# A change to a kernel

A Trainium2 kernel in Tile. Each change is traced through the code before it is run; then its result is given, and at the end why.

## The inputs

From the reference program:

~~~python
kernel_name = 'mk_conv_attn_hybrid_d2_conv_nhwc256_f6d5ab'
~~~

The reference program's inputs, by name, type and shape:

~~~text
x: float32 [4, 32, 32, 256]
L0_conv_ln1_g: float32 [256]
L0_conv_ln1_b: float32 [256]
L0_conv_w_in: float32 [256, 512]
L0_conv_b_in: float32 [512]
L0_conv_conv_w: float32 [3, 3, 1, 512]
L0_conv_conv_b: float32 [512]
L0_conv_w_x: float32 [512, 144]
L0_conv_w_dt: float32 [16, 512]
L0_conv_dt_bias: float32 [512]
L0_conv_A_log: float32 [512, 64]
L0_conv_D_skip: float32 [512]
L0_conv_ln2_g: float32 [512]
L0_conv_ln2_b: float32 [512]
L0_conv_w_out: float32 [512, 256]
L0_conv_b_out: float32 [256]
L1_attn_W_qkv: float32 [256, 768]
L1_attn_b_qkv: float32 [768]
L1_attn_W_out: float32 [256, 256]
L1_attn_b_out: float32 [256]
L1_ffn_gate_w: float32 [256, 16]
L1_ffn_gate_b: float32 [16]
L1_ffn_w1: float32 [16, 256, 512]
L1_ffn_w2: float32 [16, 256, 512]
L1_ffn_w3: float32 [16, 512, 256]
~~~

## The kernel

This version passes the check below. Parts that the changes do not touch are left out, as marked.

~~~python
from contextlib import ExitStack
import concourse.bass as bass
import concourse.tile as tile
from concourse import mybir
from concourse.masks import make_identity, make_upper_triangular
from concourse._compat import with_exitstack
F32 = mybir.dt.float32
BF16 = mybir.dt.bfloat16
I32 = mybir.dt.int32
AF = mybir.ActivationFunctionType
ALU = mybir.AluOpType
AX = mybir.AxisListType
PSUM = bass.MemoryType.PSUM
P = 128
BANK = 512
# ... lines 16 to 18 left out
def over_last(ap, n):
    return ap.unsqueeze(2).to_broadcast([ap.shape[0], ap.shape[1], n])
@with_exitstack
def conv_ssm_attn_moe_kernel(ctx: ExitStack, tc: tile.TileContext, a: dict, out: bass.AP):
    nc = tc.nc
    x = a["x"]
    NB, HH, WW, C = x.shape
# ... lines 26 to 29 left out
    NE, _, HID = a["L1_ffn_w1"].shape
    NT = L // P
    NTA = NB * NT
    CK = C // P
    DK = DN // P
    HK = HID // P
    NHALF = L // BANK
    TPB = BANK // P
# ... lines 38 to 42 left out
    of = out.rearrange("b h w c -> (b h w) c")
    const = ctx.enter_context(tc.tile_pool(name="const", bufs=1))
# ... lines 45 to 48 left out
    ident = const.tile([P, P], F32, name="ident")
    make_identity(nc, ident)
# ... lines 51 to 83 left out
    def transposed(psum, src, n, evacuate, tag):
        for ck in range(CK):
            for half in range(n // TPB):
                ps = psum.tile([P, BANK], F32, name="ps_t", tag=tag)
                for j in range(TPB):
                    nc.tensor.transpose(
                        ps[:, j * P : (j + 1) * P],
                        src[:, half * TPB + j, ck * P : (ck + 1) * P],
                        ident,
                    )
                evacuate(ck, half, ps)
    def blk(i, n=BANK):
        return slice(i * n, (i + 1) * n)
    keep0 = ctx.enter_context(tc.tile_pool(name="keep0", bufs=1))
    w_o = keep0.tile([P, DK, C], F32, name="l0_conv_w_out_sb")
    b_o = keep0.tile([P, C], F32, name="l0_conv_b_out_row")
    with ExitStack() as l0:
        w0 = l0.enter_context(tc.tile_pool(name="w0", bufs=1))
        acts = l0.enter_context(tc.tile_pool(name="acts0", bufs=2))
        pre = l0.enter_context(tc.tile_pool(name="pre", bufs=1))
        scanp = l0.enter_context(tc.tile_pool(name="scan", bufs=2))
        ps_w = l0.enter_context(tc.tile_pool(name="ps_w", bufs=3, space=PSUM))
        ps_y = l0.enter_context(tc.tile_pool(name="ps_y", bufs=1, space=PSUM))
        dram0 = l0.enter_context(tc.tile_pool(name="dram0", bufs=3, space=bass.MemoryType.DRAM))
        def bank():
            return ps_w.tile([P, BANK], F32, name="ps", tag="ps")
        x_0 = pre.tile([P, NT, C], F32, name="x_0", tag="e")
        for g in range(NHALF):
            nc.sync.dma_start(out=x_0[:, blk(g, TPB), :], in_=rows(xf, 0)[:, blk(g, TPB), :])
        g1 = load_column("L0_conv_ln1_g", CK, w0)
        b1 = load_column("L0_conv_ln1_b", CK, w0)
        w_in = load_rows("L0_conv_w_in", CK, DN, w0)
        b_in = load_column("L0_conv_b_in", DK, w0)
        cw = w0.tile([P, DK, 9], F32, name="cw")
        with nc.allow_non_contiguous_dma(reason="small, once"):
            for m in range(DK):
                nc.scalar.dma_start(
                    out=cw[:, m, :],
                    in_=a["L0_conv_conv_w"][:, :, 0, m * P : (m + 1) * P].rearrange(
                        "i j p -> p (i j)"
                    ),
                )
        cb = load_column("L0_conv_conv_b", DK, w0)
        w_x = load_rows("L0_conv_w_x", DK, R + 2 * NS, w0)
        w_dt = w0.tile([R + 1, DN], F32, name="w_dt")
        nc.sync.dma_start(out=w_dt[:R, :], in_=a["L0_conv_w_dt"])
        nc.sync.dma_start(
            out=w_dt[R : R + 1, :], in_=a["L0_conv_dt_bias"].rearrange("(o d) -> o d", o=1)
        )
        dtr = w0.tile([R + 1, BANK], F32, name="dtr")
        nc.vector.memset(dtr, 1.0)
        A = load_rows("L0_conv_A_log", DK, NS, w0)
        nc.scalar.activation(A, A, AF.Exp)
        nc.vector.tensor_scalar(A, A, -1.0, None, ALU.mult)
        dsk = load_column("L0_conv_D_skip", DK, w0)
        g2 = load_column("L0_conv_ln2_g", DK, w0)
        b2 = load_column("L0_conv_ln2_b", DK, w0)
        nc.sync.dma_start(out=w_o, in_=a["L0_conv_w_out"].rearrange("(k p) n -> p k n", p=P))
        nc.scalar.dma_start(out=b_o, in_=a["L0_conv_b_out"].partition_broadcast(P))
        every = pre.tile([P, P], F32, name="every0", tag="dg", bufs=2)
        nc.vector.memset(every, 1.0)
        def centre(w, k, n, gain):
            for i in range(k):
                nc.vector.tensor_scalar(w[:, i, :], w[:, i, :], gain[:, i : i + 1], None, ALU.mult)
            ps = bank()
            for i in range(k):
                nc.tensor.matmul(ps[:, :n], every, w[:, i, :], start=(i == 0), stop=(i == k - 1))
            for i in range(k):
                nc.vector.scalar_tensor_tensor(
                    w[:, i, :], ps[:, :n], -1.0 / (k * P), w[:, i, :], ALU.mult, ALU.add
                )
        pbi = bank()
        for m in range(DK):
            for ck in range(CK):
                nc.tensor.matmul(
                    pbi[:, m : m + 1], w_in[:, ck, blk(m, P)], b1[:, ck : ck + 1],
                    start=(ck == 0), stop=(ck == CK - 1),
                )
        nc.vector.tensor_tensor(b_in, pbi[:, :DK], b_in, ALU.add)
        centre(w_in, CK, DN, g1)
        diag_d = w0.tile([P, DK, P], F32, name="diag_d")
        diags = dram.tile([DK, 3, P, 3 * P], F32, name="diags")
        pads = []
        for m in range(DK):
            pad = keep0.tile([P, HH + 2, WW + 2], F32, name=f"pad{m}")
            nc.gpsimd.memset(pad, 0.0)
# ... lines 170 to 187 stand in the diff
        def zero_diagonals(k):
            nc.sync.dma_start(
                out=diag_b[k].rearrange("n a b -> a n b"), in_=over_middle(zero, NS // 2)
            )
        units = [(b, seg) for b in range(NB) for seg in range(NHALF)]
        made = {}
        done = set()
        alone = True
        def take():
            if alone:
                made["bg"] = bank()
            else:
                made["bg"] = ps_w.tile([P, BANK], F32, name="bg", tag="bg", bufs=1)
            return made["bg"]
        def piece(gap, eng, cost, what, bank="", need=None):
            return gap, eng, cost, what, bank, need
        def variance(mv, src, n):
            st = pre.tile([P, 6], F32, name="st", bufs=2)
            nc.vector.bn_stats(st, src)
            nc.vector.bn_aggr(mv, st)
        def logs(rs, mv):
            nc.scalar.activation(rs, mv, AF.Ln, bias=eps5)
        def roots(rs, mv, n):
            nc.scalar.activation(rs, rs, AF.Exp, scale=-0.5)
            q = pre.tile([P, n], F32, name="rs_q", tag=f"rs_q{n}")
            v = pre.tile([P, n], F32, name="rs_v", tag=f"rs_v{n}")
            nc.gpsimd.tensor_scalar(v, mv, 1e-5, None, ALU.add)
            nc.gpsimd.tensor_tensor(q, rs, rs, ALU.mult)
            nc.gpsimd.tensor_tensor(q, q, v, ALU.mult)
            nc.gpsimd.tensor_scalar(q, q, -0.5, 1.5, ALU.mult, ALU.add)
            nc.gpsimd.tensor_tensor(rs, rs, q, ALU.mult)
        rs_h = w0.tile([P, NB, NT], F32, name="rs_h")
        def head_stats(b0, b1):
            n = (b1 - b0) * NT
            mv = pre.tile([P, n, 2], F32, name="mv_h", tag=f"mv_h{n}")
            for b in range(b0, b1):
                for i in range(NT):
                    t = x_0[:, i, :]
                    if b:
                        t = pre.tile([P, C], F32, name="xs", tag="xr", bufs=2)
                        nc.sync.dma_start(out=t, in_=rows(xf, b)[:, i, :])
                    variance(mv[:, (b - b0) * NT + i, :], t, C)
            rs = rs_h[:, b0:b1, :].rearrange("p b g -> p (b g)")
            logs(rs, mv[:, :, 1])
            roots(rs, mv[:, :, 1], n)
        def load_head(b, g):
            if b == 0:
                made["xt"] = x_0[:, blk(g, TPB), :]
                return
            t = pre.tile([P, TPB, C], F32, name="xt")
            nc.sync.dma_start(out=t, in_=rows(xf, b)[:, blk(g, TPB), :])
            made["xt"] = t
        def head(b, g, lo=0, hi=TPB):
            todo = [piece(1, "SP", 0, lambda: load_head(b, g))]
            def diagonal(i):
                t = pre.tile([P, P], F32, name="dg", tag="dg", bufs=2)
                i += g * TPB
                nc.scalar.activation(t, ident, AF.Copy, scale=rs_h[:, b, i : i + 1])
                i -= g * TPB
                made["dg", i] = t
            def turned(i, ck):
                if ck == 0:
                    take()
                nc.tensor.matmul(
                    made["bg"][:, blk(ck, P)], made["xt"][:, i, blk(ck, P)], made["dg", i],
                    start=True, stop=True,
                )
            def put(i):
                if i == lo:
                    made["xT"] = pre.tile([P, CK, BANK], F32, name="xT")
                nc.vector.tensor_copy(
                    made["xT"][:, :, blk(i, P)],
                    made["bg"][:, : CK * P].rearrange("p (k t) -> p k t", k=CK),
                )
            for i in range(lo, hi):
                todo.append(piece(6 if i == lo else 1, "ACT", 0.3, lambda i=i: diagonal(i)))
                for ck in range(CK):
                    todo.append(piece(
                        0 if ck else 2, "PE", 0.22, lambda i=i, ck=ck: turned(i, ck),
                        "" if ck else "take",
                    ))
                todo.append(piece(
                    2, "ACT" if on_scalar("xT") else "DVE", 0.42, lambda i=i: put(i), "free"
                ))
            def mult(m, ck):
                if ck == 0:
                    take()
                nc.tensor.matmul(
                    made["bg"][:, : (hi - lo) * P], w_in[:, ck, blk(m, P)],
                    made["xT"][:, ck, lo * P : hi * P], start=(ck == 0), stop=(ck == CK - 1),
                )
            def put_pad(m):
                pad = pads[m][:, 1 + g * ROWS + lo * RPT : 1 + g * ROWS + hi * RPT, 1 : 1 + WW]
                bg = made["bg"][:, : (hi - lo) * P].rearrange("p (h w) -> p h w", w=WW)
                if on_scalar("pad"):
                    nc.scalar.activation(pad, bg, AF.Identity, bias=b_in[:, m : m + 1])
                else:
                    nc.vector.tensor_scalar(pad, bg, b_in[:, m : m + 1], None, ALU.add)
            for m in range(DK):
                for ck in range(CK):
                    todo.append(piece(
                        1, "PE", 0.86, lambda m=m, ck=ck: mult(m, ck), "" if ck else "take"
                    ))
                todo.append(piece(
                    3, "ACT" if on_scalar("pad") else "DVE", 0.7, lambda m=m: put_pad(m), "free"
                ))
            return todo
        def conv(v):
            b, half = units[v]
            todo = []
            def taps(q):
                m, i = divmod(q, 3)
                t = pre.tile([P, 3, P], F32, name="dgc", bufs=3)
                if v == 0:
                    for j in range(3):
                        k = 3 * i + j
                        nc.vector.tensor_scalar(
                            t[:, j, :], ident, cw[:, m, k : k + 1], None, ALU.mult
                        )
                    nc.sync.dma_start(out=diags[m, i], in_=t.rearrange("p j c -> p (j c)"))
                else:
                    nc.sync.dma_start(out=t.rearrange("p j c -> p (j c)"), in_=diags[m, i])
                made["dgc", q] = t
            def tap(m, k):
                if k == 0:
                    take()
                i, j = divmod(k, 3)
                nc.tensor.matmul(
                    made["bg"].rearrange("p (h w) -> p h w", w=WW),
                    made["dgc", m * 3 + i][:, j, :],
# ... lines 318 to 320 left out
            def put(m):
# ... lines 322 to 324 left out
                if on_scalar("xg"):
                    nc.scalar.activation(xg, made["bg"], AF.Identity, bias=cb[:, m : m + 1])
                else:
                    nc.vector.tensor_scalar(xg, made["bg"], cb[:, m : m + 1], None, ALU.add)
# ... lines 329 to 334 left out
            for m in range(DK):
                for k in range(9):
# ... lines 337 to 340 left out
                    todo.append(piece(
                        2, "PE", 0.86, lambda m=m, k=k: tap(m, k), "" if k else "take"
                    ))
                todo.append(piece(
                    3, "ACT" if on_scalar("xg") else "DVE", 0.69, lambda m=m: put(m), "free"
# ... lines 346 to 348 left out
        def dt_bc(w, needs):
            todo = []
            def low(m):
                if m == 0:
                    take()
                nc.tensor.matmul(
                    made["bg"][:R, :], w_x[:, m, :R], made["xg", w][:, m, :],
                    start=(m == 0), stop=(m == DK - 1),
                )
            def put_low():
                nc.vector.tensor_copy(dtr[:R, :], made["bg"][:R, :])
            def bc(m):
                if m == 0:
                    take()
                nc.tensor.matmul(
                    made["bg"], w_x[:, m, R:], made["xg", w][:, m, :],
                    start=(m == 0), stop=(m == DK - 1),
                )
            def put_bc():
                t = pre.tile([P, BANK], F32, name="bct")
                nc.vector.tensor_copy(t, made["bg"])
# ... lines 370 to 378 left out
            def turn_bc():
                take()
                for j in range(TPB):
                    nc.tensor.transpose(
                        made["bg"][:, blk(j, P)], made["bct"][:, blk(j, P)], ident
                    )
            def put_b():
                t = acts.tile([P, TPB, NS], F32, name="bT")
                nc.vector.tensor_copy(
                    t, made["bg"].rearrange("p (j n) -> p j n", n=P)[:, :, :NS]
                )
                made["bT", w] = t
            for m in range(DK):
                todo.append(piece(
                    4 if m == 0 else 1, "PE", 0.86, lambda m=m: low(m), "" if m else "take",
                    ("xg", w),
                ))
            todo.append(piece(2, "DVE", 0.57, put_low, "free"))
            for m in range(DK):
                todo.append(piece(1, "PE", 0.86, lambda m=m: bc(m), "" if m else "take"))
            todo.append(piece(2, "DVE", 0.69, put_bc, "free"))
            parts = [todo]
            todo = []
            def dt_raw(m):
                take()
                nc.tensor.matmul(
                    made["bg"], w_dt[:, blk(m, P)], dtr, start=True, stop=True
                )
            def put_dt(m):
# ... lines 408 to 411 left out
                nc.vector.tensor_scalar(dt, made["bg"], 0.0, None, ALU.max)
                nc.vector.scalar_tensor_tensor(
                    made["e"][:, m, :], dt, -2.0, made["bg"], ALU.mult, ALU.add
# ... lines 415 to 444 left out
            def turn_dtx(m):
                take()
                for j in range(TPB):
                    nc.tensor.transpose(
                        made["bg"][:, blk(j, P)], made["e"][:, m, blk(j, P)], ident
                    )
            def put_dtx(m):
                (nc.scalar.copy if on_scalar("dtx") else nc.vector.tensor_copy)(
                    made["dtxT", w][:, :, blk(m, P)],
                    made["bg"].rearrange("p (j d) -> p j d", d=P),
                )
            for m in range(DK):
                todo.append(piece(1, "PE", 0.86, lambda m=m: dt_raw(m), "take"))
                todo.append(piece(2, "DVE", 1.4, lambda m=m: put_dt(m), "free"))
# ... lines 459 to 473 left out
            todo.append(piece(2, "PE", 0.44, turn_bc, "take"))
            todo.append(piece(2, "DVE", 0.4, put_b, "free"))
# ... lines 476 to 479 left out
            for m in range(DK):
                todo.append(piece(4 if m == 0 else 1, "PE", 0.44, lambda m=m: turn_dtx(m), "take"))
                todo.append(piece(
                    2, "ACT" if on_scalar("dtx") else "DVE", 0.69,
                    lambda m=m: (put_dtx(m), done.add(("dt", w)) if m == DK - 1 else None), "free",
                ))
            return parts + [todo]
        def after_stats(u):
            made["mv"] = pre.tile([P, TPB, 2], F32, name="mv")
            made["rs"] = pre.tile([P, TPB], F32, name="rs")
            todo = [
                piece(1, "DVE", 0.85, lambda j=j: variance(
# ... lines 492 to 500 left out
        def after(u, need):
# ... lines 502 to 508 left out
            def residual(j):
                nc.gpsimd.tensor_tensor(made["xr", j], made["xr", j], b_o, ALU.add)
            def turned(j):
                take()
                for m in range(DK):
                    nc.tensor.transpose(
                        made["bg"][:, blk(m, P)], made["ysb", u][:, j, blk(m, P)], ident
                    )
            def put(j):
                t = pre.tile([P, DK, P], F32, name="yT")
                (nc.scalar.copy if on_scalar("yT") else nc.vector.tensor_copy)(
                    t, made["bg"].rearrange("p (m t) -> p m t", m=DK)
                )
                made["yT"] = t
            def mult(j, m):
                if m == 0:
                    take()
                nc.tensor.matmul(
                    made["bg"][:, :C], made["yT"][:, m, :], w_o[:, m, :],
                    start=(m == 0), stop=(m == DK - 1),
                )
            def add(j):
                i = half * TPB + j
                nc.vector.scalar_tensor_tensor(
                    made["xr", j], made["bg"][:, :C], made["rs"][:, j : j + 1],
# ... lines 534 to 537 left out
            for j in range(TPB):
# ... lines 539 to 542 left out
                todo.append(piece(1, "PE", 0.44, lambda j=j: turned(j), "take"))
                todo.append(piece(
                    2, "ACT" if on_scalar("yT") else "DVE", 0.69, lambda j=j: put(j), "free"
                ))
                todo.append(piece(0, "POOL", 0.73, lambda j=j: residual(j)))
                for m in range(0, DK, 2):
                    todo.append(piece(
                        1, "PE", 0.88, lambda j=j, m=m: (mult(j, m), mult(j, m + 1)),
                        "" if m else "take", need if m == 0 else None,
                    ))
                todo.append(piece(3, "DVE", 0.42, lambda j=j: add(j), "free"))
            return parts + [todo]
        def matrices():
# ... lines 556 to 581 left out
            def sums(w, n, ck):
                if ck == 0:
                    take()
                nc.tensor.matmul(
                    made["bg"][:, :n], ones1, w[:, ck, :], start=(ck == 0), stop=(ck == CK - 1)
                )
            def off_columns(w, n, ck):
                nc.vector.scalar_tensor_tensor(
                    w[:, ck, :], made["bg"][:, :n], -1.0 / C, w[:, ck, :], ALU.mult, ALU.add
                )
            def rows_of(w, m):
                nc.vector.tensor_reduce(m, w.rearrange("p (s c) -> p s c", s=2), AX.X, ALU.add)
            def off_rows(w, m, s):
                nc.vector.scalar_tensor_tensor(
                    w[:, blk(s, C)], m[:, s : s + 1].to_broadcast([P, C]), -1.0 / C,
                    w[:, blk(s, C)], ALU.mult, ALU.add,
                )
            def turn_wv(m):
                if m == 0:
                    take()
                for ck in range(CK):
                    nc.tensor.transpose(
                        made["bg"][:, m * C + ck * P : m * C + (ck + 1) * P],
                        wv[:, ck, blk(m, P)], ident,
                    )
            def put(t):
                nc.vector.tensor_copy(t.rearrange("p k c -> p (k c)"), made["bg"])
            def mult_wv(ck):
                if ck == 0:
                    take()
                for m in range(CK):
                    nc.tensor.matmul(
                        made["bg"][:, blk(ck, C)], wvT[:, m, blk(ck, P)], wout[:, m, :],
                        start=(m == 0), stop=(m == CK - 1),
                    )
            def mult_bv():
                take()
                for m in range(CK):
                    nc.tensor.matmul(
                        made["bg"][:, :C], bvw[:, m, :], wout[:, m, :],
                        start=(m == 0), stop=(m == CK - 1),
                    )
            todo = [
                piece(1, "SP", 0, load),
                piece(1, "DVE", 0.2, lambda: nc.vector.memset(ones1, 1.0)),
            ]
            for w, n in ((wqk, 2 * C), (wv, C)):
                for ck in range(CK):
                    todo.append(piece(
                        8 if ck == 0 else 1, "PE", 0.88 * n / BANK,
                        lambda w=w, n=n, ck=ck: sums(w, n, ck), "" if ck else "take",
                    ))
                for ck in range(CK):
                    todo.append(piece(
                        1 if ck else 3, "DVE", 0.69,
                        lambda w=w, n=n, ck=ck: off_columns(w, n, ck), "free" if ck else "",
                    ))
            for w, m in ((wqk[:, 0, :], mean[:, 0, :]), (wqk[:, 1, :], mean[:, 1, :]), (bqk, bmean)):
                todo.append(piece(1, "DVE", 0.69, lambda w=w, m=m: rows_of(w, m)))
                for s in range(2):
                    todo.append(piece(1, "DVE", 0.42, lambda w=w, m=m, s=s: off_rows(w, m, s)))
            for m in range(CK):
                todo.append(piece(
                    1, "PE", 0.22, lambda m=m: turn_wv(m), "" if m else "take"
                ))
            todo.append(piece(3, "DVE", 0.69, lambda: put(wvT), "free"))
            for ck in range(CK):
                todo.append(piece(
                    1, "PE", 0.88, lambda ck=ck: mult_wv(ck), "" if ck else "take"
                ))
            todo.append(piece(3, "DVE", 0.69, lambda: put(wvo), "free"))
            todo.append(piece(
                1, "DVE", 0.3, lambda: nc.vector.tensor_copy(bvw, over_last(bv, P))
            ))
            todo.append(piece(2, "PE", 0.88, lambda: mult_bv(), "take"))
            todo.append(piece(
                3, "DVE", 0.42, lambda: nc.vector.tensor_copy(bvo, made["bg"][:, :C]), "free"
            ))
            todo.append(piece(
                2, "POOL", 0.73, lambda: nc.gpsimd.tensor_tensor(bout, bvo, bout, ALU.add)
            ))
            return todo
        def on_scalar(what):
            return not alone and what in (ODD if made["u"] % 2 else EVEN)
        def run(*lists):
            for todo in lists:
                for _, _, _, what, _, _ in todo:
                    what()
        head_stats(0, 1)
# ... lines 671 to 686 stand in the diff
            u, n = steps[s]
            t = scanp.tile([P, BANK], F32, name="cb_n", bufs=4)
            nc.sync.dma_start(out=t, in_=made["cd", u][n, :].partition_broadcast(P))
            made["c", s] = t
        def by_diagonal(s, j):
            u, n = steps[s]
            return j == 0 and (n % 2 == 0) and u > 0
        def fetch_diagonal(s):
            u, n = steps[s]
            t = scanp.tile([P, P], F32, name="dgb", bufs=3)
            nc.sync.dma_start(out=t, in_=diag_b[u % 2][n // 2])
            made["dgb", s] = t
        def scale(s, j):
            u, n = steps[s]
            if by_diagonal(s, j):
                return
            t = scanp.tile([P, DN], F32, name="bx", bufs=11)
            nc.scalar.activation(
                t, made["dtxT", u][:, j, :], AF.Copy, scale=made["bT", u][:, j, n : n + 1]
            )
            made["bx", s, j] = t
        def decay(s, m):
            u, n = steps[s]
            t = scanp.tile([P, BANK], F32, name="da", bufs=6)
            nc.scalar.activation(t, made["dt", u][:, m, :], AF.Exp, scale=A[:, m, n : n + 1])
            made["da", s, m] = t
        def turn(s, m):
            t = bank()
            for j in range(TPB):
                if by_diagonal(s, j):
                    nc.tensor.matmul(
                        t[:, blk(j, P)], made["dtxT", steps[s][0]][:, j, blk(m, P)],
                        made["dgb", s], start=True, stop=True,
                    )
                else:
                    nc.tensor.transpose(t[:, blk(j, P)], made["bx", s, j][:, blk(m, P)], ident)
            made["dbx", s, m] = t
        def scan(s, m):
            u, n = steps[s]
            b, seg = units[u]
            if m == 0:
                made["h", s] = scanp.tile([P, DK, BANK + 1], F32, name="h", bufs=4)
            if seg == 0 and n == 0 and m == 0:
                last[b] = acts.tile([P, NS, DK], F32, name="last", bufs=1)
            h = made["h", s]
            nc.vector.tensor_tensor_scan(
                h[:, m, 1:], made.pop(("da", s, m)), made.pop(("dbx", s, m)),
                0.0 if seg == 0 else last[b][:, n, m : m + 1],
                ALU.mult, ALU.add,
            )
            if m == DK - 1:
                nc.gpsimd.tensor_tensor(
                    h[:, :, :BANK], h[:, :, 1:], over_middle(made["c", s], DK), ALU.mult
                )
                if seg + 1 < NHALF:
                    with nc.allow_non_contiguous_dma(reason="one element a partition"):
                        nc.sync.dma_start(out=last[b][:, n, :], in_=h[:, :, BANK])
        def add_up(s, m):
            u, n = steps[s]
            if n == 0 and m == 0:
                made["y", u] = [
                    ps_y.tile([P, DN], F32, name=f"y{j}", tag=f"y{j}") for j in range(TPB)
                ]
            for j in range(TPB):
                nc.tensor.matmul(
                    made["y", u][j][:, blk(m, P)], made["h", s][:, m, blk(j, P)],
                    ident, is_transpose=True, start=n == 0 and m == 0,
                    stop=n == NS - 1 and m == DK - 1, skip_group_check=True,
                )
        def skip(u, m, j):
            nc.tensor.matmul(
                made["y", u][j][:, blk(m, P)], made["xg", u][:, m, blk(j, P)],
                diag_d[:, m, :], start=False, stop=False, skip_group_check=True,
            )
        def close_sum(u):
            t = keep0.tile([P, TPB, DN], F32, name="ysb")
            for j in range(TPB):
                eng = nc.scalar.copy if j % 2 else nc.vector.tensor_copy
                eng(t[:, j, :], made["y", u][j])
            made["ysb", u] = t
        def beside(u):
            n = len(units)
            v = u + 2
            made["u"] = u
            lists = [[([
                piece(1, "PE", 0.22, lambda m=m, j=j: skip(u, m, j))
                for m in range(DK) for j in range(TPB)
            ], SKIP)]]
            if v < n:
# ... lines 776 to 783 stand in the diff
                    lists.append([(conv(v), CONV1)])
                    if b + 1 < NB:
                        lists[-1].append((head(b + 1, 0), HEAD0))
            if v == n:
                lists.append([(matrices(), MATS)])
            if u > 0:
                lists.append([(after_stats(u - 1), STATS)])
            if u + 1 < n:
                lists.append(list(zip(dt_bc(u + 1, ("st", u - 1) if u > 0 else None), DT)))
            else:
                lists.append([([
                    piece(1, "ACT", 1.5, lambda: logs(made["rs"], made["mv"][:, :, 1]),
                          need=("st", u - 1)),
                    piece(1, "ACT", 0.2, lambda: roots_after(u - 1)),
                ], DT[2])])
            if u > 0:
                lists.append(list(zip(after(u - 1, ("rs", u - 1)), AFTER)))
            return [
                [(lo + (hi - lo) * i / len(part), *p)
                 for part, (lo, hi) in l for i, p in enumerate(part)]
                for l in lists
            ]
        ODD, EVEN = ("pad", "xg", "yT", "dtx", ), ("yT", )
        SKIP = (11, 24)
        HEAD1, CONV0 = (14, 85), (50, 236)
        CONV1, HEAD0 = (22, 176), (200, 240)
        STATS = (11, 69)
        DT = ((11, 38), (51, 64), (81, 93), (94, 184), (185, 240))
        AFTER = ((36, 132), (139, 229))
        MATS = (44, 245)
        SLOTS = NS * DK
        LAG = 9
        FIRST, MOST = 11, 1.0
        with tc.manual_schedule():
            alone = False
            n_all = len(steps) * DK
            for s in range(4):
                fetch(s)
            for k in range(8):
                scale(*divmod(k, DK))
            for k in range(4):
                decay(*divmod(k, DK))
            for k in range(3):
                turn(*divmod(k, DK))
            lists, free, free_at, holds = [], True, 0, None
            for k in range(n_all + LAG):
                u, at = divmod(k, SLOTS)
                if k + 8 < n_all:
                    scale(*divmod(k + 8, DK))
                if k + 4 < n_all:
                    decay(*divmod(k + 4, DK))
                if k < n_all:
                    scan(*divmod(k, DK))
                if k + 3 < n_all:
                    turn(*divmod(k + 3, DK))
                if k >= LAG:
                    add_up(*divmod(k - LAG, DK))
                if k in (4, 14):
                    zero_diagonals(1 if k == 4 else 0)
                if at % DK == 1 and k > DK and k // DK + 3 < len(steps):
                    fetch(k // DK + 3)
                    if by_diagonal(k // DK + 3, 0):
                        fetch_diagonal(k // DK + 3)
                if k >= LAG and at == LAG - 1 and u > 0:
                    close_sum(u - 1)
                if u == len(units):
                    continue
                if at == FIRST:
                    lists = beside(u)
                    ready = [k] * len(lists)
                if at < FIRST:
                    continue
                used = dict.fromkeys(("PE", "DVE", "ACT", "POOL", "SP", ""), 0.0)
                while True:
                    best = None
                    for i, l in enumerate(lists):
                        if not l or ready[i] + l[0][1] > k or l[0][0] > at and i != holds:
                            continue
                        when, _, eng, c, _, pb, need = l[0]
                        if need and need not in done:
                            continue
                        if pb == "take" and not (free and free_at < k):
# ... lines 866 to 873 left out
                    _, _, eng, c, what, pb, _ = lists[i].pop(0)
# ... lines 875 to 877 left out
                    if pb == "take":
                        free, holds = False, i
                    elif pb == "free":
                        free, free_at, holds = True, k, None
                assert at < SLOTS - 1 or not any(lists), [len(l) for l in lists]
# ... lines 883 to 897 left out
    before = l1.tile([P, P], F32, name="before_t")
# ... lines 899 to 927 left out
    with tc.tile_pool(name="wa", bufs=1) as wa, tc.tile_pool(name="att", bufs=1) as att, \
            tc.tile_pool(name="sm", bufs=2) as sm, \
            tc.tile_pool(name="ps_b", bufs=2, space=PSUM) as ps_b, \
# ... lines 931 to 943 left out
        def stat(on, kind, x, i, n=NT):
# ... lines 945 to 956 left out
        def turned(x, dst, half, put):
            for ck in range(CK):
                ps = ps_b.tile([P, BANK], F32, name="ps_t", tag="pt")
                for i in range(HT):
                    nc.tensor.transpose(ps[:, blk(i, P)], x(half * HT + i)[:, blk(ck, P)], ident)
# ... lines 962 to 965 left out
        def last_turn(j):
            ps = ps_b.tile([P, BANK], F32, name="ps_l", tag="pt")
            for m in range(DK):
                nc.tensor.transpose(ps[:, blk(m, P)], ysb[:, j, blk(m, P)], ident)
            last["yT", j] = sm.tile([P, BANK], F32, name="yT")
            nc.scalar.copy(last["yT", j], ps)
        def last_product(j):
# ... lines 973 to 975 left out
            for m in range(DK):
                nc.tensor.matmul(
                    last["po", j], last["yT", j][:, blk(m, P)], w_o[:, m, :],
                    start=(m == 0), stop=(m == DK - 1),
                )
        def last_sum(j):
            t = tbs[-1][:, TPB + j, :]
            nc.gpsimd.tensor_tensor(t, t, b_o, ALU.add)
# ... lines 984 to 1024 left out
        def k2(b, half):
# ... lines 1026 to 1041 left out
            for k, m in enumerate((on["ksq"], on["k2"])):
# ... lines 1043 to 1163 left out
        def turn_g(b):
            pg = batch[b]["pg"] = ps_b.tile([P, NT, NE], F32, name="pg", tag="pq", bufs=3)
            for i in range(NT):
                nc.tensor.transpose(pg[:, i, :], batch[b]["gT"][:, blk(i, P)], ident[:NE, :NE])
        def route(b):
# ... lines 1169 to 1174 left out
            nc.vector.tensor_tensor(pr, pr, over_last(m1, NE), ALU.subtract)
# ... lines 1176 to 1179 left out
            nc.vector.tensor_tensor(pr, pr, over_last(m1, NE), ALU.mult)
# ... lines 1181 to 1186 left out
            for k, top in enumerate((m1, m2)):
                nc.vector.tensor_reduce(top, rest, AX.X, ALU.max)
                nc.vector.tensor_tensor(cand, rest, over_last(top, NE), ALU.is_equal)
# ... lines 1190 to 1195 left out
                nc.vector.tensor_tensor(hot[k], cand, over_last(first, NE), ALU.is_equal)
# ... lines 1197 to 1213 left out
            for k, top in enumerate((m1, m2)):
# ... lines 1215 to 1218 left out
            run = sm.tile([P, NE, NT], F32, name="run")
            rflat = run.rearrange("p e g -> p (e g)")
# ... lines 1221 to 1223 left out
            if b == 0:
                nc.vector.tensor_copy(counts[b], run[:, :, NT - 1])
            else:
                nc.vector.tensor_tensor(counts[b], run[:, :, NT - 1], counts[b - 1], ALU.add)
# ... lines 1228 to 1230 left out
            if b > 0:
                nc.vector.tensor_tensor(run, run, over_last(counts[b - 1], NT), ALU.add)
            yield
            sf = sm.tile([P, 2, NT], F32, name="sf")
            for k in range(2):
                pick = sm.tile([P, NT, NE], F32, name="pick")
                nc.vector.tensor_tensor(pick, hot[k], run.rearrange("p e g -> p g e"), ALU.mult)
                nc.vector.tensor_reduce(sf[:, k, :], pick, AX.X, ALU.add)
                yield
            slot = sm.tile([P, 2, NT], I32, name="slot")
# ... lines 1241 to 1249 left out
            for k in range(2):
                nc.vector.tensor_tensor(
                    qh[:, k, gs, :], over_middle(places, NT), over_last(qb[:, k, :], BS),
# ... lines 1253 to 1401 left out
    with tc.tile_pool(name="rt", bufs=1) as rt, tc.tile_pool(name="rt2", bufs=3) as rt2, \
            tc.tile_pool(name="ps_r", bufs=1, space=PSUM) as ps_r:
# ... lines 1404 to 1426 left out
        nc.tensor.transpose(pe, ef, ident)
# ... lines 1428 to 1431 left out
        for k in range(2):
            for c in range(NTA // GC):
                gs = slice(c * GC, (c + 1) * GC)
                ih = rt2.tile([P, GC, NBLK], BF16, name="ih", bufs=2)
                nc.vector.tensor_tensor(
                    ih, over_middle(blocks_h, GC), over_last(bh[:, k, gs], NBLK), ALU.is_equal
                )
                both = rt2.tile([P, GC, 2, NBLK], BF16, name="both", bufs=2)
                nc.vector.tensor_tensor(
                    both[:, :, 0, :], ih, over_last(groups[:, gs], NBLK), ALU.mult
# ... lines 1442 to 1466 left out
    with tc.tile_pool(name="ffn", bufs=2) as ffn, \
            tc.tile_pool(name="ps_x", bufs=2, space=PSUM) as ps_x, \
            tc.tile_pool(name="ps_h", bufs=4, space=PSUM) as ps_h, \
            tc.tile_pool(name="ps_f", bufs=2, space=PSUM) as ps_f, \
            tc.manual_schedule():
        AHEAD = 4
        on = {}
# ... lines 1474 to 1497 left out
        def turn_rows(i):
            px = ps_x.tile([P, CK, BS], F32, name="px")
            for ck in range(CK):
                nc.tensor.transpose(px[:, ck, :], on["xb", i][:, blk(ck, P)], ident)
# ... lines 1502 to 1504 left out
        def hidden(i, h):
# ... lines 1506 to 1508 left out
            for j in range(2):
                for s, w in enumerate(("w1", "w2")):
# ... lines 1511 to 1555 left out
    with tc.tile_pool(name="fin", bufs=4) as fin:
# ... lines 1557 to 1597 left out
~~~

## The check

Each version is built for the chip and then run in the instruction-level simulator with its race detector on. The run must end, and the outputs must be finite and agree with the reference within bounds. A version can fail by a data race, a semaphore race, a deadlock, NaN or inf, wrong values, a read of memory that it has not written, or a refusal by the build. The simulator fills memory that was never written with NaN and refuses most reads of bytes that still belong to an earlier tile. Tile gives a tile its slot at its first write; tiles of one tag take their slots in the order in which the code first writes them, while other ready work may be reordered; a deadlock over slots is found when the kernel is built.

## Change 1, to the kernel above

~~~diff
--- before.py
+++ after.py
@@ -170,18 +170,49 @@
             pads.append(pad)
         def late_weights():
             b2w = pre.tile([P, DK, P], F32, name="b2w", tag="e")
-            nc.vector.tensor_copy(b2w, over_last(b2, P))
-            pbo = bank()
+            def shift(m):
+                if m == 0:
+                    take()
+                nc.tensor.matmul(
+                    made["bg"][:, :C], b2w[:, m, :], w_o[:, m, :], start=(m == 0),
+                    stop=(m == DK - 1),
+                )
+            def gain(m):
+                nc.vector.tensor_scalar(w_o[:, m, :], w_o[:, m, :], g2[:, m : m + 1], None, ALU.mult)
+            def total(m):
+                if m == 0:
+                    take()
+                nc.tensor.matmul(
+                    made["bg"][:, :C], ones_o, w_o[:, m, :], start=(m == 0), stop=(m == DK - 1)
+                )
+            def centred(m):
+                nc.vector.scalar_tensor_tensor(
+                    w_o[:, m, :], made["bg"][:, :C], -1.0 / (DK * P), w_o[:, m, :],
+                    ALU.mult, ALU.add,
+                )
+            todo = [piece(1, "DVE", 0.5, lambda: nc.vector.tensor_copy(b2w, over_last(b2, P)))]
             for m in range(DK):
-                nc.tensor.matmul(
-                    pbo[:, :C], b2w[:, m, :], w_o[:, m, :], start=(m == 0), stop=(m == DK - 1)
-                )
-            nc.vector.tensor_tensor(b_o, pbo[:, :C], b_o, ALU.add)
-            centre(w_o, DK, C, g2)
+                todo.append(piece(1, "PE", 0.43, lambda m=m: shift(m), "" if m else "take"))
+            todo.append(piece(
+                2, "DVE", 0.42,
+                lambda: nc.vector.tensor_tensor(b_o, made["bg"][:, :C], b_o, ALU.add), "free",
+            ))
             for m in range(DK):
-                nc.vector.tensor_scalar(
-                    diag_d[:, m, :], ident, dsk[:, m : m + 1], None, ALU.mult
-                )
+                todo.append(piece(1, "DVE", 0.36, lambda m=m: gain(m)))
+            for m in range(DK):
+                todo.append(piece(1, "PE", 0.43, lambda m=m: total(m), "" if m else "take"))
+            for m in range(DK):
+                todo.append(piece(
+                    1 if m else 2, "DVE", 0.5, lambda m=m: centred(m),
+                    "free" if m == DK - 1 else "",
+                ))
+            return todo
+        ones_o = w0.tile([P, P], F32, name="ones_o")
+        nc.vector.memset(ones_o, 1.0)
+        for m in range(DK):
+            nc.vector.tensor_scalar(
+                diag_d[:, m, :], ident, dsk[:, m : m + 1], None, ALU.mult
+            )
         diag_b = [dram.tile([NS // 2, P, P], F32, name=f"diag_b{k}") for k in range(2)]
         zero = scanp.tile([P, P], F32, name="zero", tag="dgb", bufs=3)
         nc.vector.memset(zero, 0.0)
@@ -671,16 +702,14 @@
         run(head(0, 0))
         run(head(0, 1, 0, 1))
         run(conv(0))
-        run(head(0, 1, 1, TPB))
         dt_0 = dt_bc(0, None)
         run(*dt_0[:2])
+        run(head(0, 1, 1, TPB))
         conv_1 = conv(1)
-        at = [i for i, p in enumerate(conv_1) if p[4] == "free"][2] + 1
-        run(conv_1[:at])
+        most = [i for i, p in enumerate(conv_1) if p[4] == "free"][2] + 1
+        run(conv_1[:most])
         run(*dt_0[2:])
-        run(conv_1[at:])
         head_stats(1, NB)
-        late_weights()
         steps = [(u, n) for u in range(len(units)) for n in range(NS)]
         last = {}
         def fetch(s):
@@ -776,8 +805,10 @@
                 b, half = units[v]
                 if u == 0:
                     lists.append([
-                        (head(b, 0), (11, 44)), (head(b, 1), (44, 77)), (conv(v), (77, 236)),
+                        (conv_1[most:], (11, 30)), (head(b, 0), (30, 56)), (head(b, 1), (56, 82)),
+                        (conv(v), (82, 236)),
                     ])
+                    lists.append([(late_weights(), (30, 60))])
                 elif half == 0:
                     lists.append([(head(b, 1), HEAD1), (conv(v), CONV0)])
                 else:
~~~

### Trace

1. The hunks in order.
 - `late_weights` no longer issues its work. It returns pieces `shift`, `gain`, `total` and `centred`, which use `made["bg"]`, `w_o`, `b_o`, `g2` and `b2w` (pool `pre`, tag "e").
 - `ones_o` [P, P] is new in `w0`, with a memset. The `diag_d` loop moves out to setup.
 - `run(head(0, 1, 1, TPB))` moves from before `dt_bc(0, None)` to after `run(*dt_0[:2])`. It touches `x_0` (tag "e"), `dg`, `xT`, `ps` banks and `pads`.
 - `at` becomes `most`. `run(conv_1[at:])` and the eager `late_weights()` call are gone.
 - `beside(0)` gets `conv_1[most:]` in window (11,30), the heads at (30,56) and (56,82), conv at (82,236), and a new list `late_weights()` at (30,60).

2. Sizes. `w_x[:, m, R:]` multiplies into all 128 partitions and has width 2*NS, so NS = 64. `turned` in `after` fills DK blocks of 128, and `put` rearranges the whole 512-column bank with `m=DK`, so DK = 4. `SLOTS` is then 256. PSUM holds `ps` 3, `bg` 1 and y0..y3 4, which makes 8 banks, unchanged. `ones_o` adds 512 bytes a partition, a small growth.

3. `ones_o` and `diag_d`. The memset writes `ones_o` before `total` reads it as the stationary operand. `diag_d` is written from `ident` and `dsk`, both loaded earlier, and is read only by `skip`. Both operands are fp32 in SBUF, so they are legal for VectorE and TensorE. These close.

4. Arithmetic of the new `late_weights`. `shift` sums b2·w_o over m = 0..3 before `gain` alters `w_o`, as the old code did. `b_o` then takes the sum. `gain` runs four times, `total` accumulates all four rows, and `centred(m)` subtracts with -1/(DK*P). The bank is freed only at m = 3. Values match `centre(w_o, DK, C, g2)`. The reader `mult(j, m)` in `after` runs only when u > 0, long after window (30,60). This closes.

5. `conv_1[most:]` in unit 0. `most` cuts after the third "free", so group m = 3 remains. It reads `pads[3]` for batch 0. `head(b, 0)` for batch 1 overwrites that pad, but it follows in the same list and so stays behind. Does the engine label match? The pieces were made while `alone` was True, so the label is "DVE". At run time `made["u"]` is 0 and `EVEN` is ("yT",), so `put` picks VectorE. `low` for unit 1 carries need ("xg", 1). Whether `conv` adds that mark stands in left-out lines, which are not guessed at.

6. b2w against the `e` tile inside unit 0. `shift(0)` has target 30 + 30*1/18 = 31.7. `dt_raw(0)` of unit 1 has target 51 if it belongs to part 1. The chooser's lines are partly left out, but the windows place b2w's reads about 15 slots ahead. No failure is shown here.

7. The moved head. It runs `load_head(0, 1)`, which sets `made["xt"] = x_0[:, blk(g, TPB), :]`. `turned(i, ck)` then reads that view for i = 1, 2, 3. So `x_0` has readers until this call ends. `x_0` is `pre.tile(..., name="x_0", tag="e")`, and `pre` has bufs=1. Is anything of tag "e" first written between `conv(0)` and this head now?

8. What `dt_0[:2]` holds. `parts = [todo]` closes part 0 with `low` and `bc`. The next list starts with `dt_raw(m)` and `put_dt(m)` for m = 0..3. `DT` has five windows. The substitute in `beside` for the last unit places its `logs` step at `DT[2]`, and the final list is `turn_dtx`. Part 1, window (51,64), therefore fits the eight `dt_raw`/`put_dt` pieces. `run(*dt_0[:2])` then issues them before the moved head.

9. What `put_dt` writes. The line is `nc.vector.scalar_tensor_tensor(made["e"][:, m, :], dt, -2.0, made["bg"], ...)`. The tile() call for `made["e"]` is left out. Three things point to pool `pre`, tag "e": the dictionary key; the explicit `tag="e"` on `x_0` and `b2w`, which only makes sense as sharing with such a tile; and the size, DK*BANK*4 = 8192 bytes, of the order of these big scratch tiles. The old order also fits, since all heads of batch 0 came before any part of `dt_0`, so `x_0` was dead by then.

10. The new order on that one slot. The holder is `x_0`. The next first write is `put_dt(0)` into `e`, which needs `x_0` released. That release waits for the `turned` matmuls of `head(0, 1, 1, TPB)`, written later in the code. Can the scheduler pull those matmuls ahead, as this region is outside `manual_schedule`?

11. Testing that escape by bank count. With `alone` True, `take()` calls `bank()`, tag "ps", bufs=3.
 - `dt_raw(0)`, `dt_raw(1)` and `dt_raw(2)` take the three banks.
 - Each bank is read by its `put_dt(m)`, whose second instruction writes `e` while reading `made["bg"]`. None can complete while `e` has no slot, so no bank is released.
 - `dt_raw(3)` is the fourth tile of the tag and waits.
 - The head's first `take()`, for i = 1, comes after `dt_raw(3)` in tag order. It cannot get a bank.

12. The cycle follows. `e` waits for the release of `x_0`. `x_0` waits for `turned(1, 0)`. `turned(1, 0)` waits for a `ps` bank behind `dt_raw(3)`. The banks wait for `put_dt(0..2)`, which wait for `e`. Reordering ready work does not break it, since nothing in the ring is ready.

13. Could the head's data be wrong instead? No: the slot is handed over only on release, so `x_0` is not overwritten. The fault shows as a ring over slots rather than as bad values or a stale read.

14. Remaining places. `head_stats(1, NB)` forms `x_0[:, i, :]` but replaces it with `xs` for b > 0, so it makes no access. Work in unit 0 grows by eight 0.43 matmuls and one conv group, far below 245 slots of PE budget, so the `assert` looks safe.

15. Weighing. The moved head is the one serious finding. It holds on every schedule, given that `made["e"]` carries tag "e" of `pre`, which the printed lines strongly suggest but do not show. The deferred `late_weights` and `conv_1` remainder trace clean. The forecast is a deadlock over the single "e" slot, found when the kernel is built.

Verdict before the run: it deadlocks (chance of passing: 12 in 100).

### Result

The version deadlocked.

~~~text
DeadlockException: Deadlock detected!
Tile dg_424 (needed by I-425, InstActivation from kernel.py::276) is waiting for a slot of tag 'dg' (without tag= or offset=, a tile's tag is its name) of pool 'pre' (bufs=2); all of that tag's slots are held by dg_411, dg_418.
Tile dgc_456 (needed by I-457, InstDMACopy from kernel.py::340) is waiting for a slot of tag 'dgc' (without tag= or offset=, a tile's tag is its name) of pool 'pre' (bufs=3); all of that tag's slots are held by dgc_446, dgc_448, dgc_450.
Tile e_394 (needed by I-396, InstTensorScalarPtr from kernel.py::444) is waiting for a slot of tag 'e' (without tag= or offset=, a tile's tag is its name) of pool 'pre' (bufs=1); all of that tag's slots are held by x_0_95.
Tile ps_406 (needed by I-407, InstMatmult from kernel.py::435) is waiting for a slot of tag 'ps' (without tag= or offset=, a tile's tag is its name) of pool 'ps_w' (bufs=3); all of that tag's slots are held by ps_391, ps_397, ps_402.
If the tiles on a line above must be live at the same time, raise bufs= for their tag or give some of them another tag.
  line 1625, in kernel: with _tile.TileContext(nc) as tc:
~~~

## Trying a fix

Steps 10 to 12 found this ring: `e_394` waits on `x_0_95`, and `ps_406` is `dt_raw(3)` behind `ps_391`, `ps_397`, `ps_402`. `dg_424` is the moved head's third diagonal, behind `dg_411` and `dg_418`. The repair issues that head between parts 0 and 1, before `put_dt` writes `e`.

~~~diff
--- before.py
+++ after.py
@@ -704,6 +704,7 @@
         run(conv(0))
         dt_0 = dt_bc(0, None)
-        run(*dt_0[:2])
+        run(*dt_0[:1])
         run(head(0, 1, 1, TPB))
+        run(*dt_0[1:2])
         conv_1 = conv(1)
         most = [i for i, p in enumerate(conv_1) if p[4] == "free"][2] + 1
~~~

Part 0 holds only `low`, `put_low`, `bc` and `put_bc`, so every read of `x_0` now precedes the first write of `e`, and the `ps` banks can turn over. No space is added. A hidden fault could sit in unit 0: `b2w` shares tag `e` with unit 1's tile, and the left-out chooser decides whether its four `shift` reads come first. The windows favour that by about 15 slots, so passing is more likely than not. Chance of passing: 77 in 100.

The patched version passed the check.

The run confirms that issuing the head between parts 0 and 1 breaks the ring, and that no second fault stops the check; the patched version was not run on a chip. The patch cures the fault for the check. It gives up one part of the move: `dt_raw` and `put_dt` again stand behind the head. That the chooser places the `shift` reads first in unit 0 is not shown separately.

## Why change 1 failed

The rule behind the message: a tag of `pre` with one slot takes its next tile only when the last use of the tile before it is done. Before the change every head of batch 0 stood in front of `dt_bc(0, None)`, so `x_0` had no reader left when `put_dt` first wrote `made["e"]`. The `dgc` line is likely conv_1's taps, stuck behind the same ring.

On a chip. The build stops while the instructions are being ordered, so no program exists and nothing reaches a chip.

The trace in hindsight. The forecast before the run was right, by the true cause. Steps 7 to 12 decided it. Step 9 inferred that `made["e"]` has tag "e" of `pre`, since its tile() call is left out; the message confirms it. Step 8 inferred that part 1 holds `dt_raw` and `put_dt`; the message fits that. Step 5's `("xg", 1)` mark and step 6's chooser rested on left-out lines. The failing run does not settle them, though the patched version keeps those lines and passes. Step 14 counts the added work of unit 0 short: beside the eight matmuls and the conv group, `late_weights` adds ten VectorE pieces, namely the copy into `b2w`, the sum into `b_o`, four `gain` and four `centred`. The forecast did not rest on that count.

To carry over. When a block is moved later past code that first writes a tile of a tag, check whether the block still reads the tile whose slot that write needs, directly or through a stored view such as `made["xt"]`; with bufs=1 that is the tag's previous tile. Then count whether the banks or other slots that the block needs come behind ones held by the waiting writer.
